# A change to a kernel

A Trainium2 kernel in Tile for eight cores. Each change is traced through the code before it is run; then its result is given, and at the end why.

## The inputs

From the reference program:

~~~python
kernel_name = 'mk_sandwich_d1_jaxref_r4_53243c'
~~~

The reference program's inputs, by name, type and shape, before any split over the cores:

~~~text
L0_attn_x: bfloat16 [4, 1024, 512]
L0_attn_Wq: bfloat16 [512, 512]
L0_attn_Wk: bfloat16 [512, 512]
L0_attn_Wv: bfloat16 [512, 512]
L0_attn_Wo: bfloat16 [512, 512]
L0_ffn_gate_cp: bfloat16 [8134]
L0_ffn_up_cp: bfloat16 [8134]
L0_ffn_down_cp: bfloat16 [8134]
~~~

## The kernel

This version passes the check below.

~~~python
import numpy as np
HID, INTER = 512, 2048
NTOT = HID * INTER
NCTRL = int(NTOT / 128.9)
PAD = 2
RPAD = 78
CPW = NCTRL + PAD + RPAD
GT, DT = 6, 7
def _grid():
    t = np.linspace(0.0, NCTRL - 1.0, NTOT, dtype=np.float64)
    i = np.clip(np.floor(t).astype(np.int64), 0, NCTRL - 2)
    f = (t - i).astype(np.float32).astype(np.float64)
    return t, i, f
def _cubic(f):
    f2 = f * f
    f3 = f2 * f
    return 0.5 * np.stack([-f + 2 * f2 - f3, 2 - 5 * f2 + 3 * f3, f + 4 * f2 - 3 * f3, -f2 + f3], axis=-1)
def _lagrange(nodes, p):
    out = np.ones((len(p), len(nodes)))
    for n, x in enumerate(nodes):
        for m, y in enumerate(nodes):
            if m != n:
                out[:, n] *= (p - y) / (x - y)
    return out
def _nodes(l, r):
    cheb = np.cos((2 * np.arange(4) + 1) * np.pi / 8)[::-1]
    x = np.round((l + r - 1) / 2 + (r - 1 - l) / 2 * cheb / cheb[-1] * 0.97).astype(int)
    for k in range(1, 4):
        x[k] = max(x[k], x[k - 1] + 1)
    assert x[0] >= l and x[-1] < r, (l, r, x)
    return list(x)
def build():
    t, seg, f = _grid()
    seg2 = seg.reshape(INTER, 4, 128)
    f2 = f.reshape(INTER, 4, 128)
    step = (NCTRL - 1) / (NTOT - 1)
    u = (np.arange(INTER // 2) * 1024 * step) % 1.0
    order = np.argsort(u, kind="stable")
    pairs = [np.sort(order[128 * g : 128 * g + 128]) for g in range(8)]
    E = np.zeros((128, 8, 4, 32), np.float64)
    gstart = np.zeros((8, 128), np.int32)
    gtab = np.zeros((8, 128, GT, 32, 8), np.float32)
    off = np.array([4 * j + a for j in range(2) for a in range(4)])
    for g in range(8):
        ids = pairs[g]
        sg8 = seg2[2 * ids[:, None] + np.arange(2)].reshape(128, 8, 128)
        f8 = f2[2 * ids[:, None] + np.arange(2)].reshape(128, 8, 128)
        base = (sg8[:, :, 0] - off).min(1)
        gstart[g] = base - 1 + PAD
        for a in range(4):
            sg = sg8[:, a::4].reshape(256, 128)
            cuts = sorted(set(np.nonzero((np.diff(sg, axis=1) != 0).any(0))[0] + 1))
            edges = [0] + cuts + [128]
            sel = []
            for l, r in zip(edges[:-1], edges[1:]):
                nd = list(range(l, r)) if r - l <= 4 else _nodes(l, r)
                E[l:r, g, a, len(sel) : len(sel) + len(nd)] = _lagrange(nd, np.arange(l, r)) if r - l > 4 else np.eye(r - l)
                sel += nd
            assert len(sel) <= 32, len(sel)
            for j in range(2):
                w = _cubic(f8[:, 4 * j + a][:, sel])
                sh = sg8[:, 4 * j + a][:, sel] - base[:, None] - (4 * j + a)
                assert sh.min() >= 0 and sh.max() <= GT - 4, (g, a, sh.min(), sh.max())
                for k in range(128):
                    for s in range(len(sel)):
                        gtab[g, k, sh[k, s] : sh[k, s] + 4, s, 4 * j + a] = w[k, s]
    segd = seg.reshape(HID, 16, 128)
    td = t.reshape(HID, 16, 128)
    nodes = np.array([4.0, 41.0, 86.0, 123.0])
    dtab = np.zeros((128, DT, 8, 64), np.float32)
    s64 = segd[:, :, 0].reshape(128, 64)
    base = (s64 - np.arange(64)).min(1)
    dstart = (base - 1 + PAD).astype(np.int32)
    for c in range(64):
        tn = td[:, c % 16, 0].reshape(128, 4)[:, c // 16][:, None] + nodes[None] * step
        for ab in range(2):
            s = s64[:, c] + ab
            w = _cubic(tn - s[:, None])
            sh = s - base - c
            assert sh.min() >= 0 and sh.max() <= DT - 4, (sh.min(), sh.max())
            for p in range(128):
                dtab[p, sh[p] : sh[p] + 4, ab * 4 : ab * 4 + 4, c] = w[p].T
    LAB = np.zeros((8, 128, 2, 2, 128), np.float64)
    mask = np.zeros((8, 128, 2, 512), np.uint8)
    groups = []
    for r in range(8):
        for tl in range(2):
            ids = 2 * pairs[r] + tl
            groups.append(ids)
            L = _lagrange(nodes, (ids % 128).astype(float))
            for k, i in enumerate(ids):
                a = i // 128
                for ab in range(2):
                    LAB[r, 8 * a + 4 * ab : 8 * a + 4 * ab + 4, tl, ab, k] = L[k]
                mask[r, k, tl] = segd[:, a, i % 128] != segd[:, a, 0]
    return dict(E=E, gstart=gstart, gtab=gtab, dtab=dtab, dstart=dstart, LAB=LAB, mask=mask, groups=groups)
import functools
import ml_dtypes
from concourse import bass, mybir
from concourse.libnrt import (
    PhysicalAddress,
    get_dma_mask_from_physical,
    logical_to_physical_core_id,
)
BF = mybir.dt.bfloat16
F32 = mybir.dt.float32
U32 = mybir.dt.uint32
U8 = mybir.dt.uint8
ACT = mybir.ActivationFunctionType
ALU = mybir.AluOpType
AX = mybir.AxisListType
GROUPS = [list(range(8))]
EPS = 1e-5
@functools.cache
def core_address(node, logical):
    return PhysicalAddress.from_phys(logical_to_physical_core_id(logical, node, trn_type="TRN2"))
@functools.cache
def engine_mask(node, src, dst):
    phys = [logical_to_physical_core_id(c, node, trn_type="TRN2") for c in (src, dst)]
    return get_dma_mask_from_physical(*phys)
def input_shard_spec():
    return {
        "L0_attn_x": (("core_a", "core_b"), "hbm", None),
        "L0_attn_Wq": (None, "hbm"),
        "L0_attn_Wo": ("hbm", None),
    }
def kernel(tc, ins, outs):
    nc = tc.nc
    x, out = ins["L0_attn_x"], outs[0]
    T = build()
    b16 = lambda v: np.ascontiguousarray(v).astype(ml_dtypes.bfloat16)
    e_t = nc.inline_tensor(b16(T["E"].reshape(128, 1024)), name="tbl_e")
    g_t = nc.inline_tensor(b16(T["gtab"].reshape(8, 128, GT * 256)), name="tbl_g")
    d_t = nc.inline_tensor(b16(T["dtab"].reshape(128, DT * 512)), name="tbl_d")
    idx = np.stack([T["gstart"], T["gstart"], np.broadcast_to(T["dstart"], (8, 128))], axis=2)
    idx_t = nc.inline_tensor(np.ascontiguousarray(idx).astype(np.uint32), name="tbl_idx")
    lab_t = nc.inline_tensor(b16(T["LAB"].reshape(8, 16, 8, 512).transpose(0, 2, 1, 3).reshape(8, 128, 512)), name="tbl_lab")
    mask_t = nc.inline_tensor(T["mask"].reshape(8, 128, 1024), name="tbl_mask")
    id_t = nc.inline_tensor(b16(np.eye(128)), name="tbl_id")
    with (
        tc.tile_pool(name="const", bufs=1) as cpool,
        tc.tile_pool(name="work", bufs=3) as wp,
        tc.tile_pool(name="ps", bufs=8, space=bass.MemoryType.PSUM) as pp,
        tc.tile_pool(name="dram", bufs=1, space=bass.MemoryType.DRAM) as dp,
        tc.manual_schedule(),
    ):
        V, S, P, G, Q = nc.vector, nc.scalar, nc.tensor, nc.gpsimd, nc.sync
        def ps(shape=(128, 512), dt=F32):
            return pp.tile(list(shape), dt, tag="ps", name="ps")
        def sb(name, shape, dt=BF):
            return cpool.tile(list(shape), dt, name=name)
        def junk():
            return wp.tile([128, 512], BF, name="junk")[:]
        grecv = sb("grecv", [128, 1280])
        precv = sb("precv", [128, 4, 512])
        wc = sb("wc", [128, 8, 512])
        wd = [sb("wd%d" % t, [128, 8, 512]) for t in range(2)]
        every = [sb("every%d" % t, [128, 7, 512]) for t in range(2)]
        every += [sb("every%d" % k, [128, 7, 256]) for k in range(2, 6)]
        with tc.collective(replica_groups=GROUPS, shared_outs=[grecv[:], precv[:], wc[:], wd[0][:], wd[1][:]] + [e[:] for e in every], sems=13) as cc:
            body(**locals())
def body(nc, tc, cc, ins, x, out, cpool, wp, dp, V, S, P, G, Q, ps, sb, junk, grecv, precv, wc, wd, every,
         e_t, g_t, d_t, idx_t, lab_t, mask_t, id_t, **_):
    sem_g, sem_p, sem_w, sem_o = cc.sems[0:2], cc.sems[2:4], cc.sems[4:7], cc.sems[7:13]
    POOL, SP = mybir.EngineType.Pool, mybir.EngineType.SP
    def preload(f):
        S.activation(tiny[:], one[:], f)
    one = sb("one", [128, 1], F32)
    V.memset(one[:], 1.0)
    epst = sb("epst", [128, 1], F32)
    V.memset(epst[:], EPS)
    zt = sb("zt", [128, 512])
    V.memset(zt[:], 0.0)
    mhalf = sb("mhalf", [128, 1], F32)
    V.memset(mhalf[:], -0.5)
    phalf = sb("phalf", [128, 1], F32)
    V.memset(phalf[:], 0.5)
    ones = sb("ones", [128, 128], F32)
    V.memset(ones[:], 1.0)
    tiny = sb("tiny", [128, 1], F32)
    preload(ACT.Sqrt)
    warm = ps()
    def warmup(n):
        for _ in range(n):
            P.matmul(warm[:], lhsT=zt[:, 0:128], rhs=zt[:], start=True, stop=True)
    xs = sb("xs", [128, 4, 512])
    xv = x[0].rearrange("(p t) e -> p t e", t=4)
    for t in range(4):
        Q.dma_start(out=xs[:, t], in_=xv[:, t])
    pid = S.partition_id()
    idx_s = sb("idx", [128, 3], U32)
    S.dma_start(out=idx_s[:], in_=idx_t[bass.ds(pid, 1)][0])
    cps = [ins["L0_ffn_%s_cp" % n] for n in ("gate", "up", "down")]
    cpd = [dp.tile([CPW, 1], BF, name="cpd%d" % m) for m in range(3)]
    def control(m):
        Q.dma_start(out=cpd[m][PAD : PAD + NCTRL, 0], in_=cps[m][:])
    control(2)
    ident = sb("ident", [128, 128])
    Q.dma_start(out=ident[:], in_=id_t[:])
    dtab = sb("dtab", [128, DT, 8, 64])
    Q.dma_start(out=dtab[:], in_=d_t[:].rearrange("p (m n q) -> p m n q", m=DT, n=8))
    wq = sb("wq", [128, 4, 256])
    Q.dma_start(out=wq[:], in_=ins["L0_attn_Wq"][:, :].rearrange("(t p) f -> p t f", p=128))
    control(0)
    control(1)
    for m in (2, 0, 1):
        G.dma_start(out=cpd[m][0:PAD, :], in_=cps[m][0:1].unsqueeze(0).to_broadcast([PAD, 1]))
        G.dma_start(out=cpd[m][PAD + NCTRL : CPW, :], in_=cps[m][NCTRL - 1 : NCTRL].unsqueeze(0).to_broadcast([RPAD, 1]))
    pids = Q.partition_id()
    warmup(9)
    dg = sb("dg", [128, 2, 16])
    dd = sb("dd", [128, 72])
    def gather(m):
        G.indirect_dma_start(
            out=dd[:, 0 : 64 + DT - 1] if m == 2 else dg[:, m, 0 : 8 + GT - 1], out_offset=None, in_=cpd[m][:],
            in_offset=bass.IndirectOffsetOnAxis(ap=idx_s[:, m : m + 1], axis=0))
    gather(2)
    xn = sb("xn", [128, 4, 512])
    mv = sb("mv", [128, 4, 2], F32)
    rs = sb("rs", [128, 4], F32)
    gps = [ps() for _ in range(4)]
    xc = sb("xc", [128, 4, 512], F32)
    goff = [0, 512, 896, 1152]
    def gcols(buf, i):
        return buf[:, goff[i] : goff[i] + 512 - 128 * i]
    def ln1_stats(t):
        st = wp.tile([128, 6], F32, name="st")
        V.bn_stats(out=st[:], in_=xs[:, t])
        return st
    def ln1_aggr(t, st):
        V.bn_aggr(out=mv[:, t], in_=st[:])
        S.activation(rs[:, t : t + 1], mv[:, t, 1:2], ACT.Sqrt, bias=epst[:])
    def ln1_rec(t):
        V.reciprocal(out=rs[:, t : t + 1], in_=rs[:, t : t + 1])
    def ln1_apply(t):
        V.tensor_scalar(out=xn[:, t], in0=xs[:, t], scalar1=mv[:, t, 0:1], scalar2=rs[:, t : t + 1], op0=ALU.subtract, op1=ALU.mult)
    S.activation(junk(), xs[:, 1], ACT.Identity, scale=1 / 512, accum_out=mv[:, 1, 0:1])
    ln1_aggr(0, ln1_stats(0))
    st = ln1_stats(2)
    ln1_rec(0)
    S.activation(junk(), xs[:, 1], ACT.Square, scale=-1.0, bias=mv[:, 1, 0:1], accum_out=mv[:, 1, 1:2])
    ln1_aggr(2, st)
    ln1_apply(0)
    S.activation(rs[:, 1:2], mv[:, 1, 1:2], ACT.Sqrt, bias=epst[:], scale=1 / 512)
    st = ln1_stats(3)
    ln1_rec(2)
    ln1_aggr(3, st)
    ln1_apply(2)
    ln1_rec(1)
    ln1_rec(3)
    ln1_apply(1)
    ln1_apply(3)
    negm = sb("negm", [128, 4], F32)
    G.tensor_scalar(out=negm[:], in0=mv[:, :, 0], scalar1=-1.0, scalar2=1.0, op0=ALU.mult, op1=ALU.mult)
    def xcen(t):
        S.activation(xc[:, t], xs[:, t], ACT.Identity, bias=negm[:, t : t + 1])
    xcen(0)
    xcen(1)
    order = (0, 2, 1, 3)
    for t in order:
        for i in range(4):
            P.matmul(gps[i][:, 128 * i : 512], lhsT=xn[:, t, 128 * i : 128 * i + 128], rhs=xn[:, t, 128 * i : 512], start=(t == order[0]), stop=(t == order[3]))
    def evac(j, dst, src):
        if j % 2:
            V.tensor_copy(out=dst, in_=src)
        else:
            S.copy(out=dst, in_=src)
    def pair_send(sends):
        for arm in tc.SwitchCoreId([POOL], n=512):
            node, me = arm.node_id_4, arm.logical
            pa = core_address(node, me ^ 1)
            for dst, src, sem in sends:
                cc.remote_dma(dst, src, remote_sem=sem, pid=pa.pnc, routing_id=pa.rid, dma_engine_mask=engine_mask(node, me, me ^ 1))
        for dst, src, sem in sends:
            cc.wait_inc(sem, 16, acquire=[dst])
    def halves(t):
        return t[:, 0:2], t[:, 2:4]
    gsend = sb("gsend", [128, 1280])
    for i in range(4):
        evac(i, gcols(gsend, i), gps[i][:, 128 * i : 512])
    pair_send([(b[:, 0:896], a[:, 0:896], sem_g[0]) for a, b in ((gsend, grecv),)] + [(grecv[:, 896:1280], gsend[:, 896:1280], sem_g[1])])
    gather(0)
    gather(1)
    wv = sb("wv", [128, 4, 512])
    wk = sb("wk", [128, 4, 512])
    etab = sb("etab", [128, 8, 4, 32])
    lab = sb("lab", [128, 2, 2, 128])
    mask = sb("mask", [128, 2, 512], U8)
    gtab = sb("gtab", [128, GT, 32, 8])
    V.memset(wk[0:1, 0, 0:1], 0.0)
    Q.dma_start(out=wk[:], in_=ins["L0_attn_Wk"][:, :].rearrange("(t p) f -> p t f", p=128))
    wo = sb("wo", [128, 2, 512])
    Q.dma_start(out=wo[:], in_=ins["L0_attn_Wo"][:, :].rearrange("(t p) f -> p t f", p=128))
    Q.dma_start(out=gtab[:], in_=g_t[bass.ds(pids, 1)][0].rearrange("p (m s q) -> p m s q", m=GT, s=32))
    xT = sb("xT", [128, 4, 512])
    for t in range(4):
        tp = ps((128, 4, 128), BF)
        for c in range(4):
            P.transpose(tp[:, c], xn[:, t, 128 * c : 128 * c + 128], ident[:])
        evac(t, xT[:, :, 128 * t : 128 * t + 128], tp[:])
    def lower(buf, k):
        for j in range(k):
            P.matmul(gps[k][:, 128 * j : 128 * j + 128], lhsT=gcols(buf, j)[:, 128 * (k - j) : 128 * (k - j) + 128], rhs=ident[:],
                     start=False, stop=buf is grecv, skip_group_check=True)
    for k in range(1, 4):
        lower(gsend, k)
    vT = sb("vT", [128, 4, 512])
    def v_mm(vp, j, ks):
        for k in ks:
            P.matmul(vp[:], lhsT=wv[:, k, 128 * j : 128 * j + 128], rhs=xT[:, k], start=(k == 0), stop=(k == 3))
    def vblock(j, e):
        vp = ps()
        v_mm(vp, j, range(4))
        if e is not None:
            evac(e, vT[:, j], vp[:])
        return vp
    pc = sb("pc", [128, GT, 2, 32, 8])
    pcs = sb("pcs", [128, 2, 32, 8])
    pd = sb("pd", [128, DT, 8, 64])
    dm = sb("dm", [128, 4, 8, 16])
    dacc = sb("dacc", [128, 8, 64], F32)
    def d_product(m):
        V.tensor_tensor(out=pd[:, m], in0=dtab[:, m], in1=dd[:, m : m + 64].unsqueeze(1).to_broadcast([128, 8, 64]), op=ALU.mult)
    for m in range(3):
        d_product(m)
    gsb = sb("gsb", [128, 4, 512])
    for i in range(4):
        P.matmul(gps[i][:, 128 * i : 512], lhsT=ident[:], rhs=gcols(grecv, i), start=False, stop=True, skip_group_check=True)
        lower(grecv, i)
        evac(i, gsb[:, i], gps[i][:])
    V.memset(wv[0:1, 0, 0:1], 0.0)
    Q.dma_start(out=wv[:], in_=ins["L0_attn_Wv"][:, :].rearrange("(t p) f -> p t f", p=128))
    Q.dma_start(out=lab[:], in_=lab_t[bass.ds(pids, 1)][0].rearrange("p (t b i) -> p t b i", t=2, b=2))
    Q.dma_start(out=mask[:], in_=mask_t[bass.ds(pids, 1)][0].rearrange("p (t h) -> p t h", t=2))
    Q.dma_start(out=etab[:], in_=e_t[:].rearrange("p (g a s) -> p g a s", g=8, a=4))
    for m in (3, 4):
        d_product(m)
    for m in range(1, 5):
        G.tensor_tensor(out=dacc[:], in0=pd[:, 0] if m == 1 else dacc[:], in1=pd[:, m], op=ALU.add)
    for m in (5, 6):
        d_product(m)
    preload(ACT.Exp)
    t1 = sb("t1", [128, 4, 256])
    tpp = [ps((128, 2, 256)) for _ in range(2)]
    tps = [tpp[j // 2][:, j % 2] for j in range(4)]
    def hybrid(js, kk, split, f):
        for k in range(split):
            for j in js:
                f(k, j)
        for j in js:
            for k in range(split, kk):
                f(k, j)
    hybrid(range(4), 4, 3, lambda k, j: P.matmul(tps[j], lhsT=gsb[:, k, 128 * j : 128 * j + 128], rhs=wq[:, k], start=(k == 0 and j % 2 == 0), stop=(k == 3), skip_group_check=True))
    for j in range(4):
        if j % 2:
            V.tensor_scalar(out=t1[:, j], in0=tps[j], scalar1=0.25, scalar2=None, op0=ALU.mult)
        else:
            S.activation(t1[:, j], tps[j], ACT.Copy, scale=0.25)
    def c_products(ms):
        for w, m in ((w, m) for m in ms for w in range(2)):
            V.tensor_tensor(out=pc[:, m, w], in0=gtab[:, m],
                            in1=dg[:, w, m : m + 8].unsqueeze(1).to_broadcast([128, 32, 8]), op=ALU.mult)
    dac2 = sb("dac2", [128, 8, 64], F32)
    V.tensor_tensor(out=dac2[:], in0=pd[:, 5], in1=pd[:, 6], op=ALU.add)
    fold = lambda v: v.rearrange("p n (q a) -> p n q a", q=4)
    G.tensor_tensor(out=dm[:].rearrange("p q n a -> p n q a"), in0=fold(dacc[:]), in1=fold(dac2[:]), op=ALU.add)
    c_products(range(0, 2))
    so = [ps() for _ in range(2)]
    def s_mm(k, j):
        P.matmul(so[j][:], lhsT=t1[:, k, 128 * j : 128 * j + 128], rhs=wk[:, k], start=(k == 0), stop=(k == 3))
    hybrid(range(2), 4, 2, s_mm)
    wm = sb("wm", [128, 2], F32)
    for j in range(2):
        S.activation(junk(), wo[:, j], ACT.Identity, scale=1 / 512, accum_out=wm[:, j : j + 1])
    xcen(2)
    xcen(3)
    vp0 = vblock(0, None)
    at = sb("at", [128, 2, 512])
    wos = sb("wos", [128, 2, 512])
    nm = sb("nm", [128, 2], F32)
    sm = sb("sm", [128, 2], F32)
    cm = sb("cm", [128, 4, 128])
    for j in range(2):
        c = slice(j, j + 1)
        V.reduce_max(out=nm[:, c], in_=so[j][:], axis=AX.X, negate=True)
        S.activation(at[:, j], so[j][:], ACT.Exp, bias=nm[:, c], accum_out=sm[:, c])
    for j in range(2):
        c = slice(j, j + 1)
        V.reciprocal(out=sm[:, c], in_=sm[:, c])
        V.tensor_scalar(out=wos[:, j], in0=wo[:, j], scalar1=wm[:, c], scalar2=sm[:, c], op0=ALU.subtract, op1=ALU.mult)
    c_products(range(2, 3))
    preload(ACT.Sqrt)
    cps_ = ps()
    def c_sum(src, m):
        P.matmul(cps_[:].rearrange("p (w q s) -> p w q s", w=2, q=8), lhsT=ident[:], rhs=src.rearrange("p w s q -> p w q s"),
                 start=(m == 0), stop=(m == GT - 1))
    for m in range(2):
        c_sum(pc[:, m], m)
    tpd = ps((128, 4, 128), BF)
    for k in range(4):
        P.transpose(tpd[:, k], dm[:, k].rearrange("p n a -> p (n a)"), ident[:])
    dcT = sb("dcT", [128, 128, 4])
    S.copy(out=dcT[:].rearrange("r p q -> r q p"), in_=tpd[:])
    c_products(range(3, 5))
    pps = [ps() for _ in range(4)]
    hybrid(range(4), 2, 1, lambda k, j: P.matmul(pps[j][:], lhsT=at[:, k, 128 * j : 128 * j + 128], rhs=wos[:, k], start=(k == 0), stop=(k == 1)))
    psend = sb("psend", [128, 4, 512])
    for i in range(4):
        evac(i, psend[:, i], pps[i][:])
    G.tensor_tensor(out=pcs[:], in0=pc[:, 2], in1=pc[:, 3], op=ALU.add)
    pair_send(list(zip(halves(precv), halves(psend), sem_p)))
    c_products(range(5, GT))
    mine = sb("mine", [128, 3, 512])
    dsum = sb("dsum", [128, 2], F32)
    dsel = sb("dsel", [128, 2, 512])
    def lab_mm(t):
        pa, pb = ps(), ps()
        rhs = dcT[:].rearrange("r p q -> r (p q)")
        P.matmul(pa[:], lhsT=lab[:, t, 0], rhs=rhs, start=True, stop=True)
        P.matmul(pb[:], lhsT=lab[:, t, 1], rhs=rhs, start=True, stop=True)
        S.copy(out=dsel[:, t], in_=pa[:])
        V.copy_predicated(out=dsel[:, t], mask=mask[:, t], data=pb[:])
    def centre(t):
        S.activation(junk(), dsel[:, t], ACT.Identity, scale=1 / 512, accum_out=dsum[:, t : t + 1])
        V.tensor_scalar(out=mine[:, 1 + t], in0=dsel[:, t], scalar1=dsum[:, t : t + 1], scalar2=None, op0=ALU.subtract)
    def spread(dst, src, sem):
        cc.remote_dma_broadcast_einops(dst[:], src, remote_sem=sem, repeat="R p f -> S p R f")
    S.copy(out=vT[:, 0], in_=vp0[:])
    lab_mm(0)
    vblock(1, 1)
    for m in range(4, GT):
        c_sum(pc[:, m], m - 2)
    c_sum(pcs[:], GT - 1)
    centre(0)
    spread(wd[0], mine[:, 1], sem_w[0])
    S.copy(out=cm[:].rearrange("p a b -> p (a b)"), in_=cps_[:])
    pm = sb("pm", [128, 4, 512])
    for a, b, c in zip(halves(pm), halves(psend), halves(precv)):
        V.tensor_tensor(out=a, in0=b, in1=c, op=ALU.add)
    lab_mm(1)
    vp2 = ps()
    v_mm(vp2, 2, range(2))
    tpc = ps((128, 4, 128), BF)
    for k in range(4):
        P.transpose(tpc[:, k], cm[:, k], ident[:])
    S.copy(out=mine[:, 0], in_=tpc[:].rearrange("p a b -> p (a b)"))
    spread(wc, mine[:, 0], sem_w[1])
    v_mm(vp2, 2, range(2, 4))
    evac(1, vT[:, 2], vp2[:])
    centre(1)
    vblock(3, 0)
    spread(wd[1], mine[:, 2], sem_w[2])
    for dst, sem in zip((wd[0], wc, wd[1]), sem_w):
        cc.wait_inc(sem, 16, acquire=[dst[:]])
    oo = [ps() for _ in range(4)]
    def o_mm(j, ks):
        for k in ks:
            P.matmul(oo[j][:], lhsT=vT[:, k, 128 * j : 128 * j + 128], rhs=pm[:, k], start=(k == 0), stop=(k == 3))
    for j in range(3):
        o_mm(j, range(4))
    o_mm(3, range(2))
    hb = sb("hb", [128, 4, 512])
    h1 = sb("h1", [128, 4, 512], F32)
    xT2 = sb("xT2", [128, 4, 512])
    rb = sb("rb", [128, 2, 128], F32)
    diag = sb("diag", [128, 2, 128], F32)
    ss = sb("ss", [128, 28], F32)
    col = lambda k: ss[:, k : k + 1]
    M1, S1, B2, M2, R2, M3, R3 = 0, 4, 8, 12, 16, 20, 24
    def meansq(k, src):
        S.activation(junk()[:, 0 : src.shape[-1]], src, ACT.Square, scale=512**-0.5, accum_out=col(k))
    def root_pool(k, src, eps, power):
        G.tensor_scalar(out=col(k), in0=src, scalar1=eps, scalar2=1.0, op0=ALU.add, op1=ALU.mult)
        G.tensor_tensor(out=col(k), in0=col(k), in1=power[:], op=ALU.pow)
    def ln2_eps(e, t):
        e.tensor_scalar(out=col(B2 + t), in0=col(M1 + t), scalar1=EPS, scalar2=EPS, op0=ALU.add, op1=ALU.mult)
    hbf = [hb[:, 0], hb[:, 1]] + [sb("hb32%d" % t, [128, 512], F32)[:] for t in (2, 3)]
    def ln2_hb(t):
        V.scalar_tensor_tensor(out=hbf[t], in0=xc[:, t], scalar=col(S1 + t), in1=oo[t][:], op0=ALU.mult, op1=ALU.add)
    def ln2_t(t, e):
        tp = ps((128, 4, 128), BF)
        for c in range(4):
            P.transpose(tp[:, c], hb[:, t, 128 * c : 128 * c + 128], ident[:])
        if e is not None:
            (S.copy if e is S else V.tensor_copy)(out=xT2[:, :, 128 * t : 128 * t + 128], in_=tp[:])
        return tp
    def ln2_diag(t, e):
        e.tensor_scalar(out=diag[:, t], in0=ident[:], scalar1=col(R2 + t), scalar2=1.0, op0=ALU.mult, op1=ALU.mult)
    def ln2_rows(ts):
        rp = ps((128, len(ts), 128))
        for i, t in enumerate(ts):
            P.matmul(rp[:, i], lhsT=ones[:], rhs=diag[:, t], start=True, stop=True)
        return rp
    def ln2_rb(ts, rp):
        V.tensor_copy(out=rb[:, ts[0] : ts[0] + len(ts)], in_=rp[:])
    def residual(t):
        V.reciprocal(out=col(S1 + t), in_=col(S1 + t))
        G.tensor_scalar(out=h1[:, t], in0=hbf[t], scalar1=col(S1 + t), scalar2=mv[:, t, 0:1], op0=ALU.mult, op1=ALU.add)
    for t in range(2):
        meansq(M1 + t, oo[t][:])
        S.activation(col(S1 + t), col(M1 + t), ACT.Sqrt, bias=epst[:])
    ln2_hb(0)
    ln2_eps(G, 0)
    var1, cross = sb("var1", [128, 1], F32), sb("cross", [128, 1], F32)
    G.tensor_scalar(out=var1[:], in0=mv[:, 1, 1:2], scalar1=1 / 512, scalar2=EPS, op0=ALU.mult, op1=ALU.add)
    G.tensor_scalar(out=col(B2 + 1), in0=col(M1 + 1), scalar1=EPS, scalar2=var1[:], op0=ALU.add, op1=ALU.mult)
    G.tensor_tensor(out=col(B2 + 1), in0=col(B2 + 1), in1=col(M1 + 1), op=ALU.add)
    V.scalar_tensor_tensor(out=junk(), in0=xc[:, 1], scalar=2 / 512, in1=oo[1][:], op0=ALU.mult, op1=ALU.mult, accum_out=cross[:])
    meansq(M2, hb[:, 0])
    S.activation(col(R2), col(M2), ACT.Sqrt, bias=col(B2))
    S.activation(col(R2 + 1), cross[:], ACT.Sqrt, scale=col(S1 + 1), bias=col(B2 + 1))
    ln2_hb(1)
    ln2_t(0, S)
    preload(ACT.Silu)
    o_mm(3, range(2, 4))
    V.reciprocal(out=ss[:, R2 : R2 + 2], in_=ss[:, R2 : R2 + 2])
    tp1 = ln2_t(1, None)
    ln2_diag(0, V)
    ln2_diag(1, V)
    V.tensor_copy(out=xT2[:, :, 128:256], in_=tp1[:])
    inter = sb("inter", [128, 16, 512])
    acc = {}
    zs = {}
    def z_pair(n):
        h, g = divmod(n, 8)
        z = wp.tile([128, 2, 256], BF, name="z")
        zs[n], zs[n + 1] = z[:, 0], z[:, 1]
        def project(zp, cols):
            for i in range(2):
                for a in range(4):
                    P.matmul(zp[32 * a : 32 * a + 32, i], lhsT=etab[:, g + i, a], rhs=xT2[:, a, cols], start=True, stop=True, tile_position=(0, 32 * a))
        if n == 0:
            zps = [ps((128, 2, 128)) for _ in range(2)]
            project(zps[0], slice(0, 128))
            rows = [ln2_rows((t,)) for t in range(2)]
            project(zps[1], slice(128, 256))
            warmup(2)
            ln2_rb((0,), rows[0])
            V.tensor_tensor(out=z[:, :, 0:128], in0=zps[0][:], in1=rb[:, 0].unsqueeze(1).to_broadcast([128, 2, 128]), op=ALU.mult)
            S.copy(out=rb[:, 1], in_=rows[1][:, 0])
            V.tensor_tensor(out=z[:, :, 128:256], in0=zps[1][:], in1=rb[:, 1].unsqueeze(1).to_broadcast([128, 2, 128]), op=ALU.mult)
            return
        zp = ps((128, 2, 256))
        project(zp, slice(256 * h, 256 * h + 256))
        if h == 0:
            V.tensor_tensor(out=z[:], in0=zp[:], in1=rb[:].rearrange("p t c -> p (t c)").unsqueeze(1).to_broadcast([128, 2, 256]), op=ALU.mult)
        else:
            evac(g // 2, z[:], zp[:])
    def gate_up(n):
        h, g = divmod(n, 8)
        cols = slice(256 * h, 256 * h + 256)
        for i in range(2):
            gu = ps((128, 2, 256))
            P.matmul(gu[:, 0], lhsT=wc[:, g, 128 * i : 128 * i + 128], rhs=zs[n], start=True, stop=True)
            P.matmul(gu[:, 1], lhsT=wc[:, g, 256 + 128 * i : 384 + 128 * i], rhs=zs[n], start=True, stop=True)
            sg = wp.tile([128, 256], BF, name="sg")
            S.activation(sg[:], gu[:, 0], ACT.Silu)
            V.tensor_tensor(out=inter[:, 2 * g + i, cols], in0=gu[:, 1], in1=sg[:], op=ALU.mult)
    def down(t, g):
        if g == 0:
            acc[t] = ps()
        for k in (2 * g, 2 * g + 1):
            P.matmul(acc[t][:], lhsT=inter[:, k, 128 * t : 128 * t + 128], rhs=wd[k % 2][:, g],
                     start=(k == 0), stop=(k == 15))
    ov = out[:, :, :].rearrange("b s e -> (b s) e").rearrange("(r p t) e -> t p r e", r=8, t=4)
    def finish_scale(t):
        meansq(M3 + t, acc[t][:])
        if t < 2:
            root_pool(R3 + t, col(M3 + t), EPS, mhalf)
        else:
            S.activation(col(R3 + t), col(M3 + t), ACT.Sqrt, bias=epst[:])
            V.reciprocal(out=col(R3 + t), in_=col(R3 + t))
    def deliver(own, t, parts):
        for arm in tc.SwitchCoreId([POOL, SP], n=512):
            node, me = arm.node_id_4, arm.logical
            first = me - me % 8
            n = sum(bin(engine_mask(node, first + r, first)).count("1") for r in range(1, 8))
            pa = core_address(node, first)
            for k, cols, fin in parts:
                if me == first:
                    if own:
                        Q.dma_start(out=ov[t][:, 0, cols], in_=fin)
                    cc.wait_inc(sem_o[k], n, acquire=[every[k][:]])
                    Q.dma_start(out=ov[t][:, 1:8, cols], in_=every[k][:])
                else:
                    cc.remote_dma(every[k][:, me % 8 - 1], fin, remote_sem=sem_o[k], pid=pa.pnc, routing_id=pa.rid,
                                  dma_engine_mask=engine_mask(node, me, first))
    def finish(t):
        fin = sb("fin%d" % t, [128, 512])
        V.scalar_tensor_tensor(out=fin[:], in0=acc[t][:], scalar=col(R3 + t), in1=h1[:, t], op0=ALU.mult, op1=ALU.add)
        deliver(True, t, [(t, slice(0, 512), fin[:])])
    def finish_halves(t, halves_):
        parts = []
        for k in range(2):
            fin = sb("fin%d%d" % (t, k), [128, 256])
            cols = slice(256 * k, 256 * k + 256)
            V.scalar_tensor_tensor(out=fin[:], in0=halves_[k], scalar=col(R3 + t), in1=h1[:, t, cols], op0=ALU.mult, op1=ALU.add)
            S.dma_start(out=ov[t][:, 0, cols], in_=fin[:])
            parts.append((2 * t - 2 + k, cols, fin[:]))
        deliver(False, t, parts)
    def last_tile(early):
        halves_ = [ps((128, 256)) for _ in range(2)]
        for k in range(2):
            for i in range(16):
                if k == 0 and i == 0:
                    early()
                P.matmul(halves_[k][:], lhsT=inter[:, i, 384:512], rhs=wd[i % 2][:, i // 2, 256 * k : 256 * k + 256], start=(i == 0), stop=(i == 15))
            meansq(M3 + 3 * k, halves_[k][:])
            if k == 0:
                V.tensor_scalar(out=col(M3), in0=col(M3), scalar1=EPS, scalar2=None, op0=ALU.add)
        S.activation(col(R3 + 3), col(M3 + 3), ACT.Sqrt, bias=col(M3))
        V.reciprocal(out=col(R3 + 3), in_=col(R3 + 3))
        finish_halves(3, [h_[:] for h_ in halves_])
    z_pair(0)
    for n in range(16):
        if n == 0:
            for t in (2, 3):
                meansq(M1 + t, oo[t][:])
                root_pool(S1 + t, col(M1 + t), EPS, phalf)
                ln2_eps(G, t)
        if n in (3, 4):
            ln2_hb(n - 1)
        if n in (3, 4):
            t = n - 1
            meansq(M2 + t, hbf[t])
            root_pool(R2 + t, col(M2 + t), col(B2 + t), mhalf)
            G.tensor_scalar(out=hb[:, t], in0=hbf[t], scalar1=col(R2 + t), scalar2=1.0, op0=ALU.mult, op1=ALU.mult)
        if n in (5, 6):
            ln2_t(n - 3, S)
        if n in (6, 7, 8, 9):
            residual(n - 6)
        if n % 2 == 1 and n < 15:
            z_pair(n + 1)
        gate_up(n)
        if n == 1 or 3 <= n <= 9:
            down(0, max(n - 2, 0))
            down(1, max(n - 2, 0))
        if n >= 10:
            down(2, n - 10)
        if n in (10, 11):
            finish_scale(n - 10)
        if n in (11, 13):
            finish(n // 2 - 5)
    down(2, 6)
    def early():
        down(2, 7)
        preload(ACT.Sqrt)
        finish_scale(2)
        finish_halves(2, [acc[2][:, 0:256], acc[2][:, 256:512]])
    last_tile(early)
~~~

## The check

Each version is built for the chip and then run in the instruction-level simulator with its race detector on. The run must end, and the outputs must be finite and agree with the reference within bounds. A version can fail by a data race, a semaphore race, a deadlock, NaN or inf, wrong values, a read of memory that it has not written, or a refusal by the build. The simulator fills memory that was never written with NaN and refuses most reads of bytes that still belong to an earlier tile. Tile gives a tile its slot at its first write; tiles of one tag take their slots in the order in which the code first writes them, while other ready work may be reordered; a deadlock over slots is found when the kernel is built.

## Change 1, to the kernel above

~~~diff
--- before.py
+++ after.py
@@ -194,15 +194,14 @@
     cpd = [dp.tile([CPW, 1], BF, name="cpd%d" % m) for m in range(3)]
     def control(m):
         Q.dma_start(out=cpd[m][PAD : PAD + NCTRL, 0], in_=cps[m][:])
-    control(2)
+    for m in (2, 0, 1):
+        control(m)
     ident = sb("ident", [128, 128])
     Q.dma_start(out=ident[:], in_=id_t[:])
     dtab = sb("dtab", [128, DT, 8, 64])
     Q.dma_start(out=dtab[:], in_=d_t[:].rearrange("p (m n q) -> p m n q", m=DT, n=8))
     wq = sb("wq", [128, 4, 256])
     Q.dma_start(out=wq[:], in_=ins["L0_attn_Wq"][:, :].rearrange("(t p) f -> p t f", p=128))
-    control(0)
-    control(1)
     for m in (2, 0, 1):
         G.dma_start(out=cpd[m][0:PAD, :], in_=cps[m][0:1].unsqueeze(0).to_broadcast([PAD, 1]))
         G.dma_start(out=cpd[m][PAD + NCTRL : CPW, :], in_=cps[m][NCTRL - 1 : NCTRL].unsqueeze(0).to_broadcast([RPAD, 1]))
@@ -214,7 +213,8 @@
         G.indirect_dma_start(
             out=dd[:, 0 : 64 + DT - 1] if m == 2 else dg[:, m, 0 : 8 + GT - 1], out_offset=None, in_=cpd[m][:],
             in_offset=bass.IndirectOffsetOnAxis(ap=idx_s[:, m : m + 1], axis=0))
-    gather(2)
+    for m in (2, 0, 1):
+        gather(m)
     xn = sb("xn", [128, 4, 512])
     mv = sb("mv", [128, 4, 2], F32)
     rs = sb("rs", [128, 4], F32)
@@ -279,8 +279,6 @@
     for i in range(4):
         evac(i, gcols(gsend, i), gps[i][:, 128 * i : 512])
     pair_send([(b[:, 0:896], a[:, 0:896], sem_g[0]) for a, b in ((gsend, grecv),)] + [(grecv[:, 896:1280], gsend[:, 896:1280], sem_g[1])])
-    gather(0)
-    gather(1)
     wv = sb("wv", [128, 4, 512])
     wk = sb("wk", [128, 4, 512])
     etab = sb("etab", [128, 8, 4, 32])
@@ -292,11 +290,21 @@
     wo = sb("wo", [128, 2, 512])
     Q.dma_start(out=wo[:], in_=ins["L0_attn_Wo"][:, :].rearrange("(t p) f -> p t f", p=128))
     Q.dma_start(out=gtab[:], in_=g_t[bass.ds(pids, 1)][0].rearrange("p (m s q) -> p m s q", m=GT, s=32))
+    pc = sb("pc", [128, GT, 2, 32, 8])
+    cacc = sb("cacc", [128, 2, 32, 8], F32)
+    pd = sb("pd", [128, DT, 8, 64])
+    dm = sb("dm", [128, 4, 8, 16])
+    dacc = sb("dacc", [128, 8, 64], F32)
+    def d_product(m):
+        V.tensor_tensor(out=pd[:, m], in0=dtab[:, m], in1=dd[:, m : m + 64].unsqueeze(1).to_broadcast([128, 8, 64]), op=ALU.mult)
     xT = sb("xT", [128, 4, 512])
     for t in range(4):
         tp = ps((128, 4, 128), BF)
         for c in range(4):
             P.transpose(tp[:, c], xn[:, t, 128 * c : 128 * c + 128], ident[:])
+        if t == 3:
+            for m in range(3):
+                d_product(m)
         evac(t, xT[:, :, 128 * t : 128 * t + 128], tp[:])
     def lower(buf, k):
         for j in range(k):
@@ -314,15 +322,6 @@
         if e is not None:
             evac(e, vT[:, j], vp[:])
         return vp
-    pc = sb("pc", [128, GT, 2, 32, 8])
-    pcs = sb("pcs", [128, 2, 32, 8])
-    pd = sb("pd", [128, DT, 8, 64])
-    dm = sb("dm", [128, 4, 8, 16])
-    dacc = sb("dacc", [128, 8, 64], F32)
-    def d_product(m):
-        V.tensor_tensor(out=pd[:, m], in0=dtab[:, m], in1=dd[:, m : m + 64].unsqueeze(1).to_broadcast([128, 8, 64]), op=ALU.mult)
-    for m in range(3):
-        d_product(m)
     gsb = sb("gsb", [128, 4, 512])
     for i in range(4):
         P.matmul(gps[i][:, 128 * i : 512], lhsT=ident[:], rhs=gcols(grecv, i), start=False, stop=True, skip_group_check=True)
@@ -360,11 +359,18 @@
         for w, m in ((w, m) for m in ms for w in range(2)):
             V.tensor_tensor(out=pc[:, m, w], in0=gtab[:, m],
                             in1=dg[:, w, m : m + 8].unsqueeze(1).to_broadcast([128, 32, 8]), op=ALU.mult)
+    cm = sb("cm", [128, 4, 128])
+    def c_add(m):
+        acc = lambda v: v.rearrange("p w s q -> p w q s") if m == GT - 1 else v
+        dst = cm[:].rearrange("p a b -> p (a b)").rearrange("p (w q s) -> p w q s", w=2, q=8) if m == GT - 1 else cacc[:]
+        G.tensor_tensor(out=dst, in0=acc(pc[:, 0] if m == 1 else cacc[:]), in1=acc(pc[:, m]), op=ALU.add)
     dac2 = sb("dac2", [128, 8, 64], F32)
     V.tensor_tensor(out=dac2[:], in0=pd[:, 5], in1=pd[:, 6], op=ALU.add)
     fold = lambda v: v.rearrange("p n (q a) -> p n q a", q=4)
     G.tensor_tensor(out=dm[:].rearrange("p q n a -> p n q a"), in0=fold(dacc[:]), in1=fold(dac2[:]), op=ALU.add)
-    c_products(range(0, 2))
+    c_products(range(0, 4))
+    for m in range(1, 4):
+        c_add(m)
     so = [ps() for _ in range(2)]
     def s_mm(k, j):
         P.matmul(so[j][:], lhsT=t1[:, k, 128 * j : 128 * j + 128], rhs=wk[:, k], start=(k == 0), stop=(k == 3))
@@ -379,7 +385,6 @@
     wos = sb("wos", [128, 2, 512])
     nm = sb("nm", [128, 2], F32)
     sm = sb("sm", [128, 2], F32)
-    cm = sb("cm", [128, 4, 128])
     for j in range(2):
         c = slice(j, j + 1)
         V.reduce_max(out=nm[:, c], in_=so[j][:], axis=AX.X, negate=True)
@@ -388,28 +393,23 @@
         c = slice(j, j + 1)
         V.reciprocal(out=sm[:, c], in_=sm[:, c])
         V.tensor_scalar(out=wos[:, j], in0=wo[:, j], scalar1=wm[:, c], scalar2=sm[:, c], op0=ALU.subtract, op1=ALU.mult)
-    c_products(range(2, 3))
+    c_products(range(4, GT))
     preload(ACT.Sqrt)
-    cps_ = ps()
-    def c_sum(src, m):
-        P.matmul(cps_[:].rearrange("p (w q s) -> p w q s", w=2, q=8), lhsT=ident[:], rhs=src.rearrange("p w s q -> p w q s"),
-                 start=(m == 0), stop=(m == GT - 1))
-    for m in range(2):
-        c_sum(pc[:, m], m)
     tpd = ps((128, 4, 128), BF)
     for k in range(4):
         P.transpose(tpd[:, k], dm[:, k].rearrange("p n a -> p (n a)"), ident[:])
     dcT = sb("dcT", [128, 128, 4])
     S.copy(out=dcT[:].rearrange("r p q -> r q p"), in_=tpd[:])
-    c_products(range(3, 5))
+    vp1 = ps()
+    v_mm(vp1, 1, range(2))
     pps = [ps() for _ in range(4)]
     hybrid(range(4), 2, 1, lambda k, j: P.matmul(pps[j][:], lhsT=at[:, k, 128 * j : 128 * j + 128], rhs=wos[:, k], start=(k == 0), stop=(k == 1)))
     psend = sb("psend", [128, 4, 512])
     for i in range(4):
         evac(i, psend[:, i], pps[i][:])
-    G.tensor_tensor(out=pcs[:], in0=pc[:, 2], in1=pc[:, 3], op=ALU.add)
+    c_add(4)
     pair_send(list(zip(halves(precv), halves(psend), sem_p)))
-    c_products(range(5, GT))
+    c_add(5)
     mine = sb("mine", [128, 3, 512])
     dsum = sb("dsum", [128, 2], F32)
     dsel = sb("dsel", [128, 2, 512])
@@ -427,13 +427,10 @@
         cc.remote_dma_broadcast_einops(dst[:], src, remote_sem=sem, repeat="R p f -> S p R f")
     S.copy(out=vT[:, 0], in_=vp0[:])
     lab_mm(0)
-    vblock(1, 1)
-    for m in range(4, GT):
-        c_sum(pc[:, m], m - 2)
-    c_sum(pcs[:], GT - 1)
+    v_mm(vp1, 1, range(2, 4))
+    evac(1, vT[:, 1], vp1[:])
     centre(0)
     spread(wd[0], mine[:, 1], sem_w[0])
-    S.copy(out=cm[:].rearrange("p a b -> p (a b)"), in_=cps_[:])
     pm = sb("pm", [128, 4, 512])
     for a, b, c in zip(halves(pm), halves(psend), halves(precv)):
         V.tensor_tensor(out=a, in0=b, in1=c, op=ALU.add)
~~~

### Trace

1. The diff, in order.
 - `control(m)` runs for 2, 0, 1 before `ident`, `dtab` and `wq` (DRAM tiles `cpd`, queue Q).
 - All three `gather(m)` calls come right after `gather`'s definition; `gather(0)` and `gather(1)` leave their place after the first `pair_send`.
 - `pc`, `pd`, `dm`, `dacc` and `d_product` are created earlier. `pcs` (bf16) goes and `cacc` `[128, 2, 32, 8]` F32 arrives. `d_product(0..2)` moves to t == 3 of the `xT` loop.
 - `cm` is created earlier and `c_add(m)` is added on G. `c_products(0..3)` and `c_add(1..3)` come before `so`.
 - `c_products(4..5)` follows `wos`; `cps_` (PSUM tag "ps") and `c_sum` go; `vp1` takes a "ps" slot before `pps`.
 - `c_add(4)` precedes the second `pair_send` and `c_add(5)` follows it. `vblock(1, 1)` is split in two, and the `S.copy` into `cm` goes.

2. Gathers. `gather(0)` writes `dg[:, 0, 0:13]`, `gather(1)` writes `dg[:, 1, 0:13]`, and `gather(2)` writes `dd[:, 0:70]`. Their sources are `cpd[m]`, filled by `control(m)` plus two pad DMAs on G, all earlier in the text. `idx_s` is loaded by `S.dma_start` before them. Could Pool stall in a cycle? The gathers need only Q, S and G DMAs that depend on inputs. The later `pair_send` on Pool needs `gsend`, which needs no gather. No cycle exists, and Tile supplies the semaphores for these tile accesses.

3. `d_product(0..2)` at t == 3. It sits on V before `evac(3, ...)`, since 3 % 2 = 1. It reads `dtab` (Q DMA) and `dd[:, m : m + 64]`, last column 65 for m = 2 and 69 for m = 6, inside the 70 gathered. The t == 3 `tp` slot is held while V waits for `dd`. The gather is ahead of `pair_send` on Pool, so V's wait ends without needing `tp`. This closes.

4. PSUM slots, eight in tag "ps". `warm` lives until `warmup(2)` in `z_pair(0)`. After `so` is consumed by the Exp calls, the live tiles are `warm`, `vp0`, `tpd`, `vp1` and four `pps`: 1 + 1 + 1 + 1 + 4 = 8. The former count had `cps_` in the place of `vp1`. `so` is released by `reduce_max` and Exp, whose issue precedes this point and needs none of the new tiles. Next `lab_mm(0)` wants two: `vp0` is released by `S.copy(out=vT[:, 0], ...)` just before, and `tpd` by the copy into `dcT`. `vp1` is finished by `v_mm(vp1, 1, range(2, 4))` and evacuated on V after `copy_predicated`. Both `pa` and `pb` have slots before that, so no slot is awaited from an instruction behind its waiter.

5. `vp1` accumulation. k = 0 has `start`, k = 1 neither, k = 2 neither, k = 3 `stop`. Between the halves PE writes only `pps`, `pa` and `pb`, which are other tiles padded to their own banks. By the Trainium skill's page on PSUM, `first_mm` clears only the bank it writes, so the half sum survives.

6. `c_add` values. m = 1: `cacc = pc[:, 0] + pc[:, 1]`. m = 2, 3, 4 add `pc[:, m]` to `cacc`. m = 5 = GT − 1 writes `cm` viewed as w = 2, q = 8, s = 32 from `cacc` and `pc[:, 5]` permuted to p w q s. All six taps enter once. The removed `cps_` had the same (w q s) column layout, so `tpc` reads the same arrangement. Inside the function, the local `acc` does not touch the later dictionary `acc = {}`.

7. Legality of `c_add`. G reads and writes only SBUF, as GpSimd must. F32 plus bf16 operands on G already stand in the `dacc` adds; the three free dims and bf16 output match the `dm` add. Intermediate sums are F32 and rounding is smaller than through bf16 `pcs`. The producers are V's `c_products(0..3)` before `c_add(1..3)`, and `c_products(4..5)` before `c_add(4)` and `c_add(5)`. G reading its own `cacc` is elementwise on the same partitions, hence the same Q7 core.

8. Names. `pcs`, `cps_` and `c_sum` have no remaining use. `cm` is written by `c_add(5)` and first read by the `tpc` transposes, later in the text. `c_add(5)` sits behind Pool's second `pair_send`, whose peer data depends on `psend`, not on `cm`. No cross-core cycle follows.

9. Space. Does `cacc` fit? Bytes per partition, padded to 32:
 - shared buffers: 2560 + 4096 + 8192 + 16384 + 14336 + 14336 = 59904.
 - `zt` to `dd` without `idx` and the one-column tiles: 1024 + 512 + 4096 + 256 + 7168 + 2048 + 64 + 160 = 15328.
 - `xn`, `mv`, `rs`, `xc`, `negm`, `gsend`: 14944.
 - `wv`, `wk`, `etab`, `lab`, `mask`, `gtab`, `wo`: 17408; `xT`, `vT`: 8192.
 - `pc`, `pcs`, `pd`, `dm`, `dacc`: 6144 + 1024 + 7168 + 1024 + 2048 = 17408.
 - `gsb`, `t1`, `dac2`: 8192; `at`, `wos`, `cm`, `dcT`: 6144.
 - `psend`, `mine`, `dsel`, `pm`: 13312; `hb`, `h1`, `xT2`, `rb`, `diag`, `ss`: 18560.
 - `hb32` pair 4096, `inter` 16384, the `fin` tiles 4096: 24576.
 - twelve small tiles: 384; work pool, three slots each of `junk`, `st`, `z`, `sg`: 3072 + 96 + 3072 + 1536 = 7776.
 The sum is 212128.

10. The limit. The Trainium skill's SBUF page gives 224 KiB active less 16 KiB for DMA descriptors, about 208 KiB, or 212992 bytes. The earlier kernel leaves 864 bytes. The change removes `pcs` (1024) and adds `cacc` (512 × 4 = 2048), so 212128 + 1024 = 213152, which is 160 bytes over. Every `const` tile has its own name and so its own slot with `bufs=1`; no reuse between names offsets it. Unpadded small tiles would save about 400 bytes and let it fit, but the padding to 32 bytes is stated for SBUF tiles.

11. Weighing. Order, values, slots and operands close in steps 2 to 8. The remaining fault is the space in step 9, met at build time before anything runs. Its margin is only 160 bytes and the page says "≈208 KiB", so some doubt stays. The forecast is that the build finds no room for the SBUF tiles.

Verdict before the run: the build refuses it (chance of passing: 34 in 100).

### Result

The version was refused by the build.

~~~text
ValueError: Not enough space for pool "work" with 7.59375 kb per partition, max_allocated=0 in MemoryType.SB. There was 7.28125 kb per partition left
Pool allocated at kernel.py:168
~~~

## Trying a fix

Steps 9 and 10 found this. Pool "work" needs 7.59375 kb (7776 bytes) and 7.28125 kb (7456) remain, so 320 are missing. `cacc` takes 2048 bytes; `dacc`, also 512 F32 values, is dead after the `dm` add, just before `c_add(1)`, and can hold those sums.

~~~diff
--- before.py
+++ after.py
@@ -292,8 +292,8 @@
     Q.dma_start(out=gtab[:], in_=g_t[bass.ds(pids, 1)][0].rearrange("p (m s q) -> p m s q", m=GT, s=32))
     pc = sb("pc", [128, GT, 2, 32, 8])
-    cacc = sb("cacc", [128, 2, 32, 8], F32)
     pd = sb("pd", [128, DT, 8, 64])
     dm = sb("dm", [128, 4, 8, 16])
     dacc = sb("dacc", [128, 8, 64], F32)
+    cacc = dacc[:].rearrange("p n q -> p (n q)").rearrange("p (w s q) -> p w s q", w=2, s=32)
     def d_product(m):
         V.tensor_tensor(out=pd[:, m], in0=dtab[:, m], in1=dd[:, m : m + 64].unsqueeze(1).to_broadcast([128, 8, 64]), op=ALU.mult)
@@ -363,6 +363,6 @@
     def c_add(m):
         acc = lambda v: v.rearrange("p w s q -> p w q s") if m == GT - 1 else v
-        dst = cm[:].rearrange("p a b -> p (a b)").rearrange("p (w q s) -> p w q s", w=2, q=8) if m == GT - 1 else cacc[:]
-        G.tensor_tensor(out=dst, in0=acc(pc[:, 0] if m == 1 else cacc[:]), in1=acc(pc[:, m]), op=ALU.add)
+        dst = cm[:].rearrange("p a b -> p (a b)").rearrange("p (w q s) -> p w q s", w=2, q=8) if m == GT - 1 else cacc
+        G.tensor_tensor(out=dst, in0=acc(pc[:, 0] if m == 1 else cacc), in1=acc(pc[:, m]), op=ALU.add)
     dac2 = sb("dac2", [128, 8, 64], F32)
     V.tensor_tensor(out=dac2[:], in0=pd[:, 5], in1=pd[:, 6], op=ALU.add)
~~~

Removing 2048 bytes leaves 9504 for the 7776 of "work", 1728 spare. Pool reads `dacc` for `dm` before `c_add(1)` overwrites it, on the same partitions, and the sums stay F32. The new risk is the reshaped view; the larger one is a fault in the reordered gathers or PSUM slots that the build had not reached. Eight live slots still suffice, so a pass is likely. Chance of passing: 85 in 100.

The patched version passed the check.

The run confirms that with the 2048 bytes of `cacc` gone all pools fit, and that no second fault showed; it was not run on a chip. Why a shared `dacc` is safe rests on the code: the `dm` add precedes `c_add(1)` in the text, and Tile supplies the semaphores for these tile accesses. The patch cures the fault and keeps the F32 sums, giving up only the separate buffer. By the sizes, a view of the later F32 tile `hb32%d` for t = 2, created earlier, should also do; that was not run.

## Why change 1 failed

The rule that decides the case, that all SBUF pools open at the same time must fit in one partition together, comes from the message; the tile sizes come from the code. Before the change taps 2 and 3 went through `pcs`, 1024 bytes in bf16, so the pools fitted with 704 bytes to spare. The change adds a net 1024, since the other SBUF tiles in the diff are only created earlier.

On a chip. The build refuses this version, so no program exists and nothing reaches a chip.

The trace in hindsight. The forecast was right, and for the right cause; steps 9 and 10 decided it. Two figures in step 10 are false, the second repeated in step 11.

Step 10, "leaves 864 bytes": by the message it left 704 (7456 + 1024 − 7776). Step 10, "160 bytes over": the shortage is 320. Step 11, "only 160 bytes": also 320.

Step 9's tile sizes recount to 212128. The remaining 160 bytes are either a limit below 212992 or an allocation not in the sum; the printed lines do not tell which. The doubt over "≈208 KiB" is settled towards less room. The patched version keeps the order and slots that steps 2 to 8 traced, and it passed, so no fault of those kinds showed in the check.

To carry over. When a change adds an SBUF tile or enlarges one, for instance by replacing a bf16 temporary with an F32 one, add up the bytes of all SBUF pools open at the same time. Where the spare room is small, do not treat an approximate 208 KiB as an exact limit.
